# A change to a kernel

A Trainium2 kernel in Tile for eight cores. Each change is traced through the code before it is run; then its result is given, and at the end why.

## The inputs

From the reference program:

~~~python
kernel_name = 'mk_adj_preln_d1_adj_r2_1c4a02'
_drawn_inputs = setup_float32
def setup_float32(seed: int=0):
    np.random.seed(seed)
    _w = jnp.asarray
    def _rec_inputs():
        import jax
        import jax.numpy as jnp
        _gk = jax.random.key(0)
        x = 7.22e-05 + 1 * jax.random.normal(jax.random.fold_in(_gk, 1), (16, 512, 512), jnp.float32)
        _a = jax.random.bernoulli(jax.random.fold_in(_gk, 2), 0.03125, (16, 512, 512))
        _a = jnp.logical_or(_a, jnp.swapaxes(_a, -1, -2))
        _a = jnp.logical_or(_a, jnp.eye(512, dtype=bool))
        _af = _a.astype(jnp.float32)
        _af = _af * jax.random.uniform(jax.random.fold_in(_gk, 3), (16, 512, 512), jnp.float32, 0.05, 4.42607)
        adj = _af
        return (x, adj)
    x, adj = _rec_inputs()
    def _L0_gnn_setup():
        import jax, jax.numpy as jnp
        import numpy as np
        NUM_HEADS = 16
        key = jax.random.key(0)
        ks = jax.random.split(key, 7)
        B, N, D = (16, 256, 512)
        return {'x': jax.random.normal(ks[0], (B, N, D), dtype=jnp.float32), 'spatial_encoding': jax.random.normal(ks[1], (B, N, N), dtype=jnp.float32), 'edge_encoding': jax.random.normal(ks[2], (B, N, N), dtype=jnp.float32), 'Wq': jax.random.normal(ks[3], (D, D), dtype=jnp.float32) * D ** (-0.5), 'Wk': jax.random.normal(ks[4], (D, D), dtype=jnp.float32) * D ** (-0.5), 'Wv': jax.random.normal(ks[5], (D, D), dtype=jnp.float32) * D ** (-0.5), 'Wo': jax.random.normal(ks[6], (D, D), dtype=jnp.float32) * D ** (-0.5)}
    _L0_gnn_all = _L0_gnn_setup()
    _L0_gnn_in = {k: v for k, v in _L0_gnn_all.items() if k in ('Wq', 'Wk', 'Wv', 'Wo')}
    del _L0_gnn_all
    return {'x': x, 'adj': adj, 'L0_gnn_Wq': _L0_gnn_in['Wq'], 'L0_gnn_Wk': _L0_gnn_in['Wk'], 'L0_gnn_Wv': _L0_gnn_in['Wv'], 'L0_gnn_Wo': _L0_gnn_in['Wo']}
def setup_float32(seed=0):
    import zlib
    import numpy as np
    out = dict(_drawn_inputs(seed))
    spreads = {}
    factors = {'L0_gnn_Wq': 3.249, 'L0_gnn_Wk': 3.203}
    for name, (base, spread) in spreads.items():
        noise = np.random.default_rng([zlib.crc32(name.encode()), seed]).standard_normal(out[name].shape)
        drawn = base * np.exp(spread * noise) if base else spread * noise
        out[name] = jnp.asarray(drawn.astype(out[name].dtype))
    for name, factor in factors.items():
        out[name] = (out[name] * factor).astype(out[name].dtype)
    return out
def setup_inputs():
    return {k: jnp.asarray(v).astype(jnp.bfloat16) for k, v in setup_float32(0).items()}
~~~

## The kernel

This version passes the check below.

~~~python
import concourse.bass as bass
import concourse.mybir as mybir
import concourse.tile as tile
from concourse.libnrt import (
    PhysicalAddress,
    get_dma_mask_from_physical,
    logical_to_physical_core_id,
)
BF = mybir.dt.bfloat16
F32 = mybir.dt.float32
AF = mybir.ActivationFunctionType
ALU = mybir.AluOpType
ENG = mybir.EngineType
NB = 2
N = 512
D = 512
T = 4
G = 4
HPG = 4
HD = 32
SCALE = float(D) ** -0.5
EPS = 1e-5
def input_shard_spec():
    ax = ("core_a", "core_b", "hbm")
    return {"x": (ax, None, None), "adj": (ax, None, None)}
def kernel(tc, ins, outs):
    nc = tc.nc
    out = outs[0]
    x, adj = ins["x"], ins["adj"]
    wins = {k: ins["L0_gnn_W" + k] for k in "qkvo"}
    with (
        tc.sbuf_pool(name="const", bufs=1) as cp,
        tc.sbuf_pool(name="work", bufs=2) as wp,
        tc.psum_pool(name="ps", bufs=3) as ps,
    ):
        ident = cp.tile([128, 128], BF, name="ident")
        nc.gpsimd.memset(ident[:], 1.0)
        nc.gpsimd.affine_select(
            out=ident[:], in_=ident[:], compare_op=ALU.is_equal, fill=0.0,
            base=0, pattern=[[-1, 128]], channel_multiplier=1,
        )
        epsn = cp.tile([128, 1], F32, name="epsn")
        nc.gpsimd.memset(epsn[:], -0.5)
        chunks = [(0, 0, 4), (1, 0, 2), (1, 2, 2)]
        recv = [cp.tile([128, 7, L * D], BF, name=f"recv{i}") for i, (_, _, L) in enumerate(chunks)]
        xs = [cp.tile([128, T, D], BF, name=f"xs{b}") for b in range(NB)]
        an = [cp.tile([128, T, N], BF, name=f"an{b}") for b in range(NB)]
        wn = {k: cp.tile([128, 4, D], BF, name=f"wn_{k}", tag="wn", bufs=3) for k in "qkvo"}
        wt = {k: cp.tile([128, 4, D], BF, name=f"wt_{k}") for k in "qkvo"}
        def load_x(b, eng):
            for h in range(2):
                eng.dma_start(
                    out=xs[b][:, 2 * h:2 * h + 2, :],
                    in_=x[b].rearrange("(p t) d -> p t d", t=T)[:, 2 * h:2 * h + 2, :],
                )
        def load_w(k, eng):
            for h in range(2):
                eng.dma_start(
                    out=wn[k][:, 2 * h:2 * h + 2, :],
                    in_=wins[k].rearrange("(c p) d -> p c d", p=128)[:, 2 * h:2 * h + 2, :],
                )
        def load_adj(b, eng):
            eng.dma_start(out=an[b][:], in_=adj[b].rearrange("(p t) m -> p t m", t=T))
        load_x(0, nc.sync)
        load_w("q", nc.scalar)
        load_w("k", nc.sync)
        load_adj(0, nc.sync)
        load_w("v", nc.scalar)
        load_x(1, nc.sync)
        load_adj(1, nc.sync)
        load_w("o", nc.sync)
        va = [cp.tile([128, T, 16, HD + 1], BF, name=f"va{b}") for b in range(NB)]
        for b in range(NB):
            nc.gpsimd.memset(va[b][:, :, :, HD:HD + 1], 1.0)
        hT = [cp.tile([128, 4, N], BF, name=f"hT{b}", tag="hy", bufs=3) for b in range(NB)]
        ET = [cp.tile([128, T, N], BF, name=f"ET{b}") for b in range(NB)]
        qT = [[cp.tile([128, N], BF, name=f"qT{b}{g}") for g in range(G)] for b in range(NB)]
        kT = [[cp.tile([128, N], BF, name=f"kT{b}{g}") for g in range(G)] for b in range(NB)]
        osb = [cp.tile([128, T, D], BF, name=f"osb{b}") for b in range(NB)]
        oT = [[cp.tile([128, N], BF, name=f"oT{b}{g}") for g in range(G)] for b in range(NB)]
        ysb = [cp.tile([128, T, D], BF, name=f"y{b}", tag="hy", bufs=3) for b in range(NB)]
        def m_tile(dt=F32):
            return ps.tile([128, 2048 // mybir.dt.size(dt)], dt, name="m", tag="m", bufs=2)
        def transpose4(dst, srcs):
            pt = m_tile(BF)
            for i, s in enumerate(srcs):
                nc.tensor.transpose(pt[:, i * 128:(i + 1) * 128], s, ident[:])
            return pt[:, :512].rearrange("p (a b) -> p a b", a=4)
        def w_t(k, eb, on_act=False):
            pt = transpose4(None, [wn[k][:, eb, dk * 128:(dk + 1) * 128] for dk in range(4)])
            if on_act:
                nc.scalar.copy(wt[k][:, :, eb * 128:(eb + 1) * 128], pt)
            else:
                nc.vector.tensor_copy(wt[k][:, :, eb * 128:(eb + 1) * 128], pt)
        def layernorm(b):
            xh = wp.tile([128, T, D], BF, name="xh", tag="xh", bufs=1)
            st = wp.tile([128, T, 6], F32, name="st")
            mv = wp.tile([128, T, 2], F32, name="mv")
            rs = wp.tile([128, T], F32, name="rs")
            ve = wp.tile([128, T], F32, name="ve")
            nb = wp.tile([128, T], F32, name="nb")
            for t in range(T):
                nc.vector.bn_stats(st[:, t, :], xs[b][:, t, :])
            for t in range(T):
                nc.vector.bn_aggr(mv[:, t, :], st[:, t, :])
            nc.vector.tensor_scalar(ve[:], mv[:, :, 1], EPS, None, ALU.add)
            nc.gpsimd.tensor_tensor(rs[:], ve[:], epsn[:].to_broadcast([128, T]), ALU.pow)
            nc.vector.scalar_tensor_tensor(
                out=nb[:], in0=mv[:, :, 0], scalar=-1.0, in1=rs[:], op0=ALU.mult, op1=ALU.mult
            )
            for t in range(T):
                nc.gpsimd.tensor_scalar(
                    xh[:, t, :], xs[b][:, t, :], rs[:, t:t + 1], nb[:, t:t + 1], ALU.mult, ALU.add
                )
            for t in range(T):
                pt = transpose4(None, [xh[:, t, dk * 128:(dk + 1) * 128] for dk in range(4)])
                nc.vector.tensor_scalar(hT[b][:, :, t * 128:(t + 1) * 128], pt, 0.0, None, ALU.max)
        def adj_t(b, t):
            cols = an[b][:].rearrange("p t (q u) -> p t u q", u=T)
            pt = transpose4(None, [cols[:, tt, t, :] for tt in range(T)])
            nc.scalar.activation(
                ET[b][:, t, :].rearrange("p (a c) -> p a c", a=4), pt, AF.Exp, scale=2.0
            )
        def qk(b, g):
            for k, dst in (("q", qT), ("k", kT)):
                pm = m_tile()
                for dk in range(4):
                    nc.tensor.matmul(
                        pm[:], lhsT=wt[k][:, dk, g * 128:(g + 1) * 128], rhs=hT[b][:, dk, :],
                        start=dk == 0, stop=dk == 3,
                    )
                if k == "q":
                    nc.vector.tensor_scalar(dst[b][g][:], pm[:], SCALE, None, ALU.mult)
                else:
                    nc.vector.tensor_copy(dst[b][g][:], pm[:])
        def v_proj(b, t):
            pm = m_tile()
            for dk in range(4):
                nc.tensor.matmul(
                    pm[:], lhsT=hT[b][:, dk, t * 128:(t + 1) * 128], rhs=wt["v"][:, dk, :],
                    start=dk == 0, stop=dk == 3,
                )
            nc.vector.tensor_copy(
                va[b][:, t, :, :HD], pm[:].rearrange("p (h d) -> p h d", d=HD)
            )
        def scores(b, g, t0, L):
            W = 128 * L
            per = 512 // W
            P = [wp.tile([128, T, 2, W], BF, name="P", tag="P", bufs=4) for _ in range(2)]
            for u in range(T // per):
                for pair in range(2):
                    S = ps.tile([128, 2, 512], F32, name="S", tag="S", bufs=3)
                    with tc.high_priority():
                        for j in range(2):
                            h4 = pair * 2 + j
                            r = slice(h4 * HD, (h4 + 1) * HD)
                            for i in range(per):
                                mt = u * per + i
                                nc.tensor.matmul(
                                    S[:, j, i * W:(i + 1) * W],
                                    lhsT=kT[b][g][r, mt * 128:(mt + 1) * 128],
                                    rhs=qT[b][g][r, t0 * 128:t0 * 128 + W],
                                    start=True, stop=True, tile_position=(h4 * HD, 0),
                                )
                        pe = wp.tile([128, 2, per, W], BF, name="pe", tag="pe", bufs=4)
                        nc.scalar.activation(
                            pe[:], S[:].rearrange("p j (i w) -> p j i w", w=W), AF.Exp
                        )
                    for j in range(2):
                        nc.vector.tensor_tensor(
                            P[pair][:, u * per:(u + 1) * per, j, :],
                            pe[:, j, :, :],
                            ET[b][:, u * per:(u + 1) * per, t0 * 128:t0 * 128 + W],
                            ALU.mult,
                        )
            return P
        def pv(b, g, t0, L, P):
            for pair in range(2):
                om = m_tile()
                ov = om[:, :L * 2 * (HD + 1)].rearrange("p (l j c) -> p l j c", l=L, j=2)
                for l in range(L):
                    for j in range(2):
                        h = g * HPG + pair * 2 + j
                        for mt in range(T):
                            nc.tensor.matmul(
                                ov[:, l, j, :],
                                lhsT=P[pair][:, mt, j, l * 128:(l + 1) * 128],
                                rhs=va[b][:, mt, h, :],
                                start=mt == 0, stop=mt == T - 1,
                            )
                rec = wp.tile([128, L, 2, 1], F32, name="rec", tag="rec", bufs=4)
                nc.vector.reciprocal(rec[:], ov[:, :, :, HD:HD + 1])
                h0 = (g * HPG + pair * 2) * HD
                nc.vector.tensor_tensor(
                    osb[b][:, t0:t0 + L, h0:h0 + 2 * HD].rearrange("p l (j c) -> p l j c", j=2),
                    ov[:, :, :, :HD], rec[:].to_broadcast([128, L, 2, HD]), ALU.mult,
                )
            pt = m_tile(BF)
            for l in range(L):
                nc.tensor.transpose(
                    pt[:, l * 128:(l + 1) * 128],
                    osb[b][:, t0 + l, g * 128:(g + 1) * 128], ident[:],
                )
            nc.vector.tensor_copy(oT[b][g][:, t0 * 128:(t0 + L) * 128], pt[:, :L * 128])
        def out_proj(b, t):
            pm = m_tile()
            for g in range(G):
                nc.tensor.matmul(
                    pm[:], lhsT=oT[b][g][:, t * 128:(t + 1) * 128], rhs=wt["o"][:, g, :],
                    start=g == 0, stop=g == G - 1,
                )
            nc.vector.tensor_tensor(ysb[b][:, t, :], pm[:], xs[b][:, t, :], ALU.add)
        with tc.collective(
            replica_groups=[list(range(8))], shared_outs=[r[:] for r in recv], sems=len(chunks)
        ) as cc:
            def exchange(ci):
                b, t0, L = chunks[ci]
                mine = ysb[b][:, t0:t0 + L, :].rearrange("p t d -> p (t d)")
                for arm in tc.SwitchCoreId([ENG.Pool, ENG.SP], n=128):
                    lead = arm.logical - arm.logical % 8
                    root = logical_to_physical_core_id(lead, arm.node_id_4)
                    if arm.logical == lead:
                        total = 0
                        for r in range(1, 8):
                            other = logical_to_physical_core_id(lead + r, arm.node_id_4)
                            total += bin(get_dma_mask_from_physical(other, root)).count("1")
                        rows = out.rearrange("(r b) (p t) d -> r b p t d", b=NB, t=T)
                        nc.sync.dma_start(
                            out=rows[0, b, :, t0:t0 + L, :], in_=ysb[b][:, t0:t0 + L, :]
                        )
                        if ci == 0:
                            cc.wait_entry_barrier(synchronizes=[])
                        cc.wait_inc(cc.sems[ci], total, acquire=[recv[ci][:]])
                        for r in range(1, 8):
                            nc.sync.dma_start(
                                out=rows[r, b, :, t0:t0 + L, :],
                                in_=recv[ci][:, r - 1, :].rearrange("p (t d) -> p t d", t=L),
                            )
                    else:
                        pa = PhysicalAddress.from_phys(root, node_id=arm.node_id_4)
                        cc.remote_dma(
                            recv[ci][:, arm.logical - lead - 1, :], mine,
                            remote_sem=cc.sems[ci], pid=pa.pnc, routing_id=pa.rid,
                            dma_engine_mask=get_dma_mask_from_physical(int(arm) % 128, root),
                        )
            w_t("q", 0, True)
            w_t("k", 0, True)
            layernorm(0)
            qk(0, 0)
            for t in range(T):
                adj_t(0, t)
            for eb in range(4):
                w_t("v", eb, True)
            steps = [(0, g, 0, 4) for g in range(G)]
            for t0, L in ((0, 2), (2, 2)):
                steps += [(1, g, t0, L) for g in range(G)]
            pend = None
            for si, (b, g, t0, L) in enumerate(steps):
                P = scores(b, g, t0, L)
                if si == 0:
                    for t in range(T):
                        v_proj(0, t)
                if si < 3:
                    w_t("q", si + 1)
                    w_t("k", si + 1)
                    qk(0, si + 1)
                if si == 1:
                    layernorm(1)
                    for t in range(T):
                        adj_t(1, t)
                if si == 2:
                    for eb in range(4):
                        w_t("o", eb)
                if si == 3:
                    qk(1, 0)
                    for t in range(T):
                        v_proj(1, t)
                if 4 <= si < 7:
                    qk(1, si - 3)
                if pend is not None:
                    pv(*pend[1], pend[0])
                    pb, pg, pt0, pL = pend[1]
                    if pg == G - 1:
                        for t in range(pt0, pt0 + pL):
                            out_proj(pb, t)
                        exchange(chunks.index((pb, pt0, pL)))
                pend = (P, (b, g, t0, L))
            pv(*pend[1], pend[0])
            pb, pg, pt0, pL = pend[1]
            for t in range(pt0, pt0 + pL):
                out_proj(pb, t)
            exchange(len(chunks) - 1)
~~~

## The check

Each version is built for the chip and then run in the instruction-level simulator with its race detector on. The run must end, and the outputs must be finite and agree with the reference within bounds. A version can fail by a data race, a semaphore race, a deadlock, NaN or inf, wrong values, a read of memory that it has not written, or a refusal by the build. The simulator fills memory that was never written with NaN and refuses most reads of bytes that still belong to an earlier tile. Tile gives a tile its slot at its first write; tiles of one tag take their slots in the order in which the code first writes them, while other ready work may be reordered; a deadlock over slots is found when the kernel is built.

## Change 1, to the kernel above

~~~diff
--- before.py
+++ after.py
@@ -39,36 +39,37 @@
             out=ident[:], in_=ident[:], compare_op=ALU.is_equal, fill=0.0,
             base=0, pattern=[[-1, 128]], channel_multiplier=1,
         )
-        epsn = cp.tile([128, 1], F32, name="epsn")
-        nc.gpsimd.memset(epsn[:], -0.5)
+        epst = cp.tile([128, 1], F32, name="epst")
+        nc.gpsimd.memset(epst[:], EPS)
         chunks = [(0, 0, 4), (1, 0, 2), (1, 2, 2)]
         recv = [cp.tile([128, 7, L * D], BF, name=f"recv{i}") for i, (_, _, L) in enumerate(chunks)]
         xs = [cp.tile([128, T, D], BF, name=f"xs{b}") for b in range(NB)]
         an = [cp.tile([128, T, N], BF, name=f"an{b}") for b in range(NB)]
         wn = {k: cp.tile([128, 4, D], BF, name=f"wn_{k}", tag="wn", bufs=3) for k in "qkvo"}
         wt = {k: cp.tile([128, 4, D], BF, name=f"wt_{k}") for k in "qkvo"}
-        def load_x(b, eng):
-            for h in range(2):
-                eng.dma_start(
-                    out=xs[b][:, 2 * h:2 * h + 2, :],
-                    in_=x[b].rearrange("(p t) d -> p t d", t=T)[:, 2 * h:2 * h + 2, :],
-                )
-        def load_w(k, eng):
-            for h in range(2):
-                eng.dma_start(
-                    out=wn[k][:, 2 * h:2 * h + 2, :],
-                    in_=wins[k].rearrange("(c p) d -> p c d", p=128)[:, 2 * h:2 * h + 2, :],
-                )
+        def load_x(b, ts, eng):
+            eng.dma_start(
+                out=xs[b][:, ts, :], in_=x[b].rearrange("(p t) d -> p t d", t=T)[:, ts, :]
+            )
+        def load_w(k, cs, eng):
+            eng.dma_start(
+                out=wn[k][:, cs, :], in_=wins[k].rearrange("(c p) d -> p c d", p=128)[:, cs, :]
+            )
         def load_adj(b, eng):
             eng.dma_start(out=an[b][:], in_=adj[b].rearrange("(p t) m -> p t m", t=T))
-        load_x(0, nc.sync)
-        load_w("q", nc.scalar)
-        load_w("k", nc.sync)
+        load_x(0, slice(0, 1), nc.sync)
+        load_x(0, slice(1, 2), nc.scalar)
+        load_x(0, slice(2, 3), nc.sync)
+        load_x(0, slice(3, 4), nc.scalar)
+        load_w("q", slice(0, 1), nc.sync)
+        load_w("k", slice(0, 1), nc.scalar)
         load_adj(0, nc.sync)
-        load_w("v", nc.scalar)
-        load_x(1, nc.sync)
+        load_w("q", slice(1, 4), nc.sync)
+        load_w("k", slice(1, 4), nc.sync)
+        load_w("v", slice(0, 4), nc.sync)
+        load_x(1, slice(0, 4), nc.sync)
         load_adj(1, nc.sync)
-        load_w("o", nc.sync)
+        load_w("o", slice(0, 4), nc.sync)
         va = [cp.tile([128, T, 16, HD + 1], BF, name=f"va{b}") for b in range(NB)]
         for b in range(NB):
             nc.gpsimd.memset(va[b][:, :, :, HD:HD + 1], 1.0)
@@ -81,58 +82,63 @@
         ysb = [cp.tile([128, T, D], BF, name=f"y{b}", tag="hy", bufs=3) for b in range(NB)]
         def m_tile(dt=F32):
             return ps.tile([128, 2048 // mybir.dt.size(dt)], dt, name="m", tag="m", bufs=2)
-        def transpose4(dst, srcs):
+        def transpose_n(srcs):
             pt = m_tile(BF)
             for i, s in enumerate(srcs):
                 nc.tensor.transpose(pt[:, i * 128:(i + 1) * 128], s, ident[:])
-            return pt[:, :512].rearrange("p (a b) -> p a b", a=4)
-        def w_t(k, eb, on_act=False):
-            pt = transpose4(None, [wn[k][:, eb, dk * 128:(dk + 1) * 128] for dk in range(4)])
-            if on_act:
-                nc.scalar.copy(wt[k][:, :, eb * 128:(eb + 1) * 128], pt)
-            else:
-                nc.vector.tensor_copy(wt[k][:, :, eb * 128:(eb + 1) * 128], pt)
+            n = len(srcs)
+            return pt[:, :n * 128].rearrange("p (a b) -> p a b", a=n)
+        def evac(dst, src, on_act):
+            with tc.high_priority():
+                if on_act:
+                    nc.scalar.copy(dst, src)
+                else:
+                    nc.vector.tensor_copy(dst, src)
+        def w_t(k, eb, on_act=True):
+            pt = transpose_n([wn[k][:, eb, dk * 128:(dk + 1) * 128] for dk in range(4)])
+            evac(wt[k][:, :, eb * 128:(eb + 1) * 128], pt, on_act)
+        xh = [None, None]
         def layernorm(b):
-            xh = wp.tile([128, T, D], BF, name="xh", tag="xh", bufs=1)
+            xh[b] = wp.tile([128, T, D], BF, name="xh", tag="xh", bufs=1)
             st = wp.tile([128, T, 6], F32, name="st")
             mv = wp.tile([128, T, 2], F32, name="mv")
+            ln = wp.tile([128, T], F32, name="ln")
             rs = wp.tile([128, T], F32, name="rs")
-            ve = wp.tile([128, T], F32, name="ve")
-            nb = wp.tile([128, T], F32, name="nb")
             for t in range(T):
                 nc.vector.bn_stats(st[:, t, :], xs[b][:, t, :])
             for t in range(T):
                 nc.vector.bn_aggr(mv[:, t, :], st[:, t, :])
-            nc.vector.tensor_scalar(ve[:], mv[:, :, 1], EPS, None, ALU.add)
-            nc.gpsimd.tensor_tensor(rs[:], ve[:], epsn[:].to_broadcast([128, T]), ALU.pow)
-            nc.vector.scalar_tensor_tensor(
-                out=nb[:], in0=mv[:, :, 0], scalar=-1.0, in1=rs[:], op0=ALU.mult, op1=ALU.mult
-            )
+            nc.scalar.activation(ln[:], mv[:, :, 1], AF.Ln, bias=epst[:])
+            nc.scalar.activation(rs[:], ln[:], AF.Exp, scale=-0.5)
             for t in range(T):
-                nc.gpsimd.tensor_scalar(
-                    xh[:, t, :], xs[b][:, t, :], rs[:, t:t + 1], nb[:, t:t + 1], ALU.mult, ALU.add
-                )
-            for t in range(T):
-                pt = transpose4(None, [xh[:, t, dk * 128:(dk + 1) * 128] for dk in range(4)])
+                nc.vector.tensor_scalar(
+                    xh[b][:, t, :], xs[b][:, t, :], mv[:, t, 0:1], rs[:, t:t + 1],
+                    ALU.subtract, ALU.mult,
+                )
+        def h_t(b, t):
+            pt = transpose_n([xh[b][:, t, dk * 128:(dk + 1) * 128] for dk in range(4)])
+            with tc.high_priority():
                 nc.vector.tensor_scalar(hT[b][:, :, t * 128:(t + 1) * 128], pt, 0.0, None, ALU.max)
         def adj_t(b, t):
             cols = an[b][:].rearrange("p t (q u) -> p t u q", u=T)
-            pt = transpose4(None, [cols[:, tt, t, :] for tt in range(T)])
-            nc.scalar.activation(
-                ET[b][:, t, :].rearrange("p (a c) -> p a c", a=4), pt, AF.Exp, scale=2.0
-            )
-        def qk(b, g):
-            for k, dst in (("q", qT), ("k", kT)):
-                pm = m_tile()
-                for dk in range(4):
-                    nc.tensor.matmul(
-                        pm[:], lhsT=wt[k][:, dk, g * 128:(g + 1) * 128], rhs=hT[b][:, dk, :],
-                        start=dk == 0, stop=dk == 3,
-                    )
+            pt = transpose_n([cols[:, tt, t, :] for tt in range(T)])
+            with tc.high_priority():
+                nc.scalar.activation(
+                    ET[b][:, t, :].rearrange("p (a c) -> p a c", a=4), pt, AF.Exp, scale=2.0
+                )
+        def qk(k, b, g):
+            dst = (qT if k == "q" else kT)[b][g]
+            pm = m_tile()
+            for dk in range(4):
+                nc.tensor.matmul(
+                    pm[:], lhsT=wt[k][:, dk, g * 128:(g + 1) * 128], rhs=hT[b][:, dk, :],
+                    start=dk == 0, stop=dk == 3,
+                )
+            with tc.high_priority():
                 if k == "q":
-                    nc.vector.tensor_scalar(dst[b][g][:], pm[:], SCALE, None, ALU.mult)
+                    nc.vector.tensor_scalar(dst[:], pm[:], SCALE, None, ALU.mult)
                 else:
-                    nc.vector.tensor_copy(dst[b][g][:], pm[:])
+                    nc.vector.tensor_copy(dst[:], pm[:])
         def v_proj(b, t):
             pm = m_tile()
             for dk in range(4):
@@ -140,68 +146,66 @@
                     pm[:], lhsT=hT[b][:, dk, t * 128:(t + 1) * 128], rhs=wt["v"][:, dk, :],
                     start=dk == 0, stop=dk == 3,
                 )
-            nc.vector.tensor_copy(
-                va[b][:, t, :, :HD], pm[:].rearrange("p (h d) -> p h d", d=HD)
-            )
-        def scores(b, g, t0, L):
+            evac(va[b][:, t, :, :HD], pm[:].rearrange("p (h d) -> p h d", d=HD), True)
+        Ps = {}
+        def visit(b, g, t0, L, u):
             W = 128 * L
             per = 512 // W
-            P = [wp.tile([128, T, 2, W], BF, name="P", tag="P", bufs=4) for _ in range(2)]
-            for u in range(T // per):
+            P = wp.tile([128, HPG, per, W], BF, name="P", tag="P", bufs=10)
+            Ps[b, g, t0, u] = P
+            S = [ps.tile([128, 2, 512], F32, name="S", tag="S", bufs=3) for _ in range(2)]
+            with tc.high_priority():
+                for i in range(per):
+                    mt = u * per + i
+                    for h4 in range(HPG):
+                        r = slice(h4 * HD, (h4 + 1) * HD)
+                        nc.tensor.matmul(
+                            S[h4 // 2][:, h4 % 2, i * W:(i + 1) * W],
+                            lhsT=kT[b][g][r, mt * 128:(mt + 1) * 128],
+                            rhs=qT[b][g][r, t0 * 128:t0 * 128 + W],
+                            start=True, stop=True, tile_position=(h4 * HD, 0),
+                        )
                 for pair in range(2):
-                    S = ps.tile([128, 2, 512], F32, name="S", tag="S", bufs=3)
-                    with tc.high_priority():
-                        for j in range(2):
-                            h4 = pair * 2 + j
-                            r = slice(h4 * HD, (h4 + 1) * HD)
-                            for i in range(per):
-                                mt = u * per + i
-                                nc.tensor.matmul(
-                                    S[:, j, i * W:(i + 1) * W],
-                                    lhsT=kT[b][g][r, mt * 128:(mt + 1) * 128],
-                                    rhs=qT[b][g][r, t0 * 128:t0 * 128 + W],
-                                    start=True, stop=True, tile_position=(h4 * HD, 0),
-                                )
-                        pe = wp.tile([128, 2, per, W], BF, name="pe", tag="pe", bufs=4)
-                        nc.scalar.activation(
-                            pe[:], S[:].rearrange("p j (i w) -> p j i w", w=W), AF.Exp
+                    nc.scalar.activation(
+                        P[:, 2 * pair:2 * pair + 2, :, :],
+                        S[pair][:].rearrange("p j (i w) -> p j i w", w=W), AF.Exp,
+                    )
+        def bias(b, g, t0, L, u):
+            W = 128 * L
+            per = 512 // W
+            P = Ps[b, g, t0, u]
+            e = ET[b][:, u * per:(u + 1) * per, t0 * 128:t0 * 128 + W]
+            nc.vector.tensor_tensor(
+                P[:], P[:], e.unsqueeze(1).to_broadcast([128, HPG, per, W]), ALU.mult
+            )
+        def pv(b, g, t0, L, pair):
+            per = 4 // L
+            om = m_tile()
+            ov = om[:, :L * 2 * (HD + 1)].rearrange("p (l j c) -> p l j c", l=L, j=2)
+            for l in range(L):
+                for j in range(2):
+                    h4 = pair * 2 + j
+                    for mt in range(T):
+                        nc.tensor.matmul(
+                            ov[:, l, j, :],
+                            lhsT=Ps[b, g, t0, mt // per][:, h4, mt % per, l * 128:(l + 1) * 128],
+                            rhs=va[b][:, mt, g * HPG + h4, :],
+                            start=mt == 0, stop=mt == T - 1,
                         )
-                    for j in range(2):
-                        nc.vector.tensor_tensor(
-                            P[pair][:, u * per:(u + 1) * per, j, :],
-                            pe[:, j, :, :],
-                            ET[b][:, u * per:(u + 1) * per, t0 * 128:t0 * 128 + W],
-                            ALU.mult,
-                        )
-            return P
-        def pv(b, g, t0, L, P):
-            for pair in range(2):
-                om = m_tile()
-                ov = om[:, :L * 2 * (HD + 1)].rearrange("p (l j c) -> p l j c", l=L, j=2)
-                for l in range(L):
-                    for j in range(2):
-                        h = g * HPG + pair * 2 + j
-                        for mt in range(T):
-                            nc.tensor.matmul(
-                                ov[:, l, j, :],
-                                lhsT=P[pair][:, mt, j, l * 128:(l + 1) * 128],
-                                rhs=va[b][:, mt, h, :],
-                                start=mt == 0, stop=mt == T - 1,
-                            )
-                rec = wp.tile([128, L, 2, 1], F32, name="rec", tag="rec", bufs=4)
+            rec = wp.tile([128, L, 2, 1], F32, name="rec", tag="rec", bufs=4)
+            h0 = (g * HPG + pair * 2) * HD
+            with tc.high_priority():
                 nc.vector.reciprocal(rec[:], ov[:, :, :, HD:HD + 1])
-                h0 = (g * HPG + pair * 2) * HD
                 nc.vector.tensor_tensor(
                     osb[b][:, t0:t0 + L, h0:h0 + 2 * HD].rearrange("p l (j c) -> p l j c", j=2),
                     ov[:, :, :, :HD], rec[:].to_broadcast([128, L, 2, HD]), ALU.mult,
                 )
-            pt = m_tile(BF)
-            for l in range(L):
-                nc.tensor.transpose(
-                    pt[:, l * 128:(l + 1) * 128],
-                    osb[b][:, t0 + l, g * 128:(g + 1) * 128], ident[:],
-                )
-            nc.vector.tensor_copy(oT[b][g][:, t0 * 128:(t0 + L) * 128], pt[:, :L * 128])
+        def o_t(b, g, t0, L):
+            pt = transpose_n([osb[b][:, t0 + l, g * 128:(g + 1) * 128] for l in range(L)])
+            with tc.high_priority():
+                nc.vector.tensor_copy(
+                    oT[b][g][:, t0 * 128:(t0 + L) * 128].rearrange("p (a c) -> p a c", a=L), pt
+                )
         def out_proj(b, t):
             pm = m_tile()
             for g in range(G):
@@ -209,7 +213,8 @@
                     pm[:], lhsT=oT[b][g][:, t * 128:(t + 1) * 128], rhs=wt["o"][:, g, :],
                     start=g == 0, stop=g == G - 1,
                 )
-            nc.vector.tensor_tensor(ysb[b][:, t, :], pm[:], xs[b][:, t, :], ALU.add)
+            with tc.high_priority():
+                nc.vector.tensor_tensor(ysb[b][:, t, :], pm[:], xs[b][:, t, :], ALU.add)
         with tc.collective(
             replica_groups=[list(range(8))], shared_outs=[r[:] for r in recv], sems=len(chunks)
         ) as cc:
@@ -243,50 +248,65 @@
                             remote_sem=cc.sems[ci], pid=pa.pnc, routing_id=pa.rid,
                             dma_engine_mask=get_dma_mask_from_physical(int(arm) % 128, root),
                         )
-            w_t("q", 0, True)
-            w_t("k", 0, True)
-            layernorm(0)
-            qk(0, 0)
-            for t in range(T):
-                adj_t(0, t)
-            for eb in range(4):
-                w_t("v", eb, True)
-            steps = [(0, g, 0, 4) for g in range(G)]
-            for t0, L in ((0, 2), (2, 2)):
-                steps += [(1, g, t0, L) for g in range(G)]
-            pend = None
-            for si, (b, g, t0, L) in enumerate(steps):
-                P = scores(b, g, t0, L)
-                if si == 0:
-                    for t in range(T):
-                        v_proj(0, t)
-                if si < 3:
-                    w_t("q", si + 1)
-                    w_t("k", si + 1)
-                    qk(0, si + 1)
-                if si == 1:
-                    layernorm(1)
-                    for t in range(T):
-                        adj_t(1, t)
-                if si == 2:
-                    for eb in range(4):
-                        w_t("o", eb)
-                if si == 3:
-                    qk(1, 0)
-                    for t in range(T):
-                        v_proj(1, t)
-                if 4 <= si < 7:
-                    qk(1, si - 3)
-                if pend is not None:
-                    pv(*pend[1], pend[0])
-                    pb, pg, pt0, pL = pend[1]
-                    if pg == G - 1:
-                        for t in range(pt0, pt0 + pL):
-                            out_proj(pb, t)
-                        exchange(chunks.index((pb, pt0, pL)))
-                pend = (P, (b, g, t0, L))
-            pv(*pend[1], pend[0])
-            pb, pg, pt0, pL = pend[1]
-            for t in range(pt0, pt0 + pL):
-                out_proj(pb, t)
-            exchange(len(chunks) - 1)
+            fill = {
+                0: [("at", 0, 0), ("at", 0, 1), ("wt", "q", 1), ("wt", "k", 1)],
+                1: [("at", 0, 2), ("at", 0, 3), ("q", 0, 1)],
+                2: [("k", 0, 1), ("wt", "v", 0), ("wt", "v", 1)],
+                3: [("wt", "v", 2), ("wt", "v", 3), ("v", 0, 0)],
+                4: [("v", 0, 1), ("wt", "q", 2), ("wt", "k", 2)],
+                5: [("v", 0, 2), ("v", 0, 3)],
+                6: [("pv", 0, 0, 0, 4, 0), ("q", 0, 2)],
+                7: [("pv", 0, 0, 0, 4, 1), ("k", 0, 2), ("ot", 0, 0, 0, 4)],
+                8: [("wt", "q", 3), ("wt", "k", 3), ("ln", 1)],
+                9: [("pv", 0, 1, 0, 4, 0), ("q", 0, 3)],
+                10: [("pv", 0, 1, 0, 4, 1), ("k", 0, 3), ("ot", 0, 1, 0, 4)],
+                11: [("ht", 1, 0), ("ht", 1, 1), ("at", 1, 0), ("at", 1, 1)],
+                12: [("ht", 1, 2), ("ht", 1, 3), ("at", 1, 2), ("at", 1, 3)],
+                13: [("pv", 0, 2, 0, 4, 0), ("pv", 0, 2, 0, 4, 1)],
+                14: [("q", 1, 0), ("wt", "o", 0), ("wt", "o", 1), ("ot", 0, 2, 0, 4)],
+                15: [("k", 1, 0), ("wt", "o", 2), ("wt", "o", 3)],
+                16: [("q", 1, 1), ("v", 1, 0)],
+                17: [("k", 1, 1), ("pv", 0, 3, 0, 4, 0)],
+                18: [("q", 1, 2), ("pv", 0, 3, 0, 4, 1)],
+                19: [("k", 1, 2), ("ot", 0, 3, 0, 4), ("v", 1, 1)],
+                20: [("q", 1, 3), ("v", 1, 2)],
+                21: [("k", 1, 3), ("v", 1, 3)],
+                22: [("op", 0, 0), ("pv", 1, 0, 0, 2, 0), ("pv", 1, 0, 0, 2, 1)],
+                23: [("op", 0, 1), ("op", 0, 2), ("ot", 1, 0, 0, 2)],
+                24: [("op", 0, 3), ("ex", 0), ("pv", 1, 1, 0, 2, 0), ("pv", 1, 1, 0, 2, 1)],
+                25: [("pv", 1, 2, 0, 2, 0), ("pv", 1, 2, 0, 2, 1), ("ot", 1, 1, 0, 2)],
+                26: [("pv", 1, 3, 0, 2, 0), ("pv", 1, 3, 0, 2, 1), ("ot", 1, 2, 0, 2)],
+                27: [("ot", 1, 3, 0, 2), ("op", 1, 0)],
+                28: [("op", 1, 1), ("ex", 1), ("pv", 1, 0, 2, 2, 0), ("pv", 1, 0, 2, 2, 1)],
+                29: [("ot", 1, 0, 2, 2)],
+                30: [("pv", 1, 1, 2, 2, 0), ("pv", 1, 1, 2, 2, 1)],
+                31: [("ot", 1, 1, 2, 2)],
+                32: [("pv", 1, 2, 2, 2, 0), ("pv", 1, 2, 2, 2, 1),
+                     ("ot", 1, 2, 2, 2), ("pv", 1, 3, 2, 2, 0), ("pv", 1, 3, 2, 2, 1),
+                     ("ot", 1, 3, 2, 2), ("op", 1, 2), ("op", 1, 3), ("ex", 2)],
+            }
+            ops = {
+                "wt": w_t, "at": adj_t, "ht": h_t, "v": v_proj, "pv": pv, "ot": o_t,
+                "op": out_proj, "ex": exchange, "ln": layernorm,
+                "q": lambda b, g: qk("q", b, g), "k": lambda b, g: qk("k", b, g),
+            }
+            visits = [(0, g, 0, 4, u) for g in range(G) for u in range(4)]
+            visits += [(1, g, t0, 2, u) for t0 in (0, 2) for g in range(G) for u in range(2)]
+            with tc.manual_schedule(engines={ENG.PE}):
+                warm = m_tile()
+                for _ in range(40):
+                    nc.tensor.matmul(warm[:, :128], lhsT=ident[:], rhs=ident[:], start=True, stop=True)
+                w_t("q", 0)
+                w_t("k", 0)
+                layernorm(0)
+                for t in range(T):
+                    h_t(0, t)
+                qk("q", 0, 0)
+                qk("k", 0, 0)
+                for i, v in enumerate(visits):
+                    visit(*v)
+                    for f in fill[i]:
+                        ops[f[0]](*f[1:])
+                    bias(*v)
+                for f in fill[32]:
+                    ops[f[0]](*f[1:])
~~~

### Trace

1. The diff, hunk by hunk.
- `epsn` (-0.5) becomes `epst` (EPS), still [128,1] F32.
- `load_x` and `load_w` take slices. The x0 quarters and first q/k chunks are spread over sync and scalar; the other loads go on sync. The buffers are `xs` and `wn` (tag wn, 3 slots).
- `transpose4` becomes `transpose_n`; `evac` is added; `w_t` defaults to ACT.
- `layernorm` uses ACT Ln/Exp and a DVE subtract/mult; `h_t` is split off; `xh` becomes a list.
- `qk` handles one of q/k per call; `v_proj` evacuates on ACT.
- `scores` becomes `visit` plus `bias`. Tag P goes from 4 to 10 slots with shape [128,4,per,W]; tag pe is gone.
- `pv` runs per pair, and `o_t` is split off.
- The driver becomes a `fill` table under `tc.manual_schedule(engines={ENG.PE})`, with 40 warm matmuls.

2. Loads. Does every byte of `xs[0]` and `wn` still get written? The x0 slices 0:1, 1:2, 2:3, 3:4 cover T=4. q and k get 0:1 and 1:4; v, o and x1 get 0:4. The slot order in tag wn is q, k, v, then o in v's slot. The o load waits for the last read of `wn["v"]`, `("wt", "v", 3)` in fill 3. The sync queue holds only exchanges behind that load, and everything up to fill 3 uses earlier loads. No cycle arises.

3. Layernorm. `nc.scalar.activation(ln[:], mv[:, :, 1], AF.Ln, bias=epst[:])` gives ln(var+1e-5), since ACTIVATE computes func(scale·in+bias). `epst` is memset by gpsimd under that name before this read. `AF.Exp, scale=-0.5` then gives (var+eps)^-0.5. The DVE op computes (x - mean)·rstd with pointer scalars `mv[:, t, 0:1]` and `rs[:, t:t + 1]`. The Trainium skill's VectorE page requires two pointer scalars to share a dtype; both are F32. The value equals the old x·rs + (-mean·rs), and the relu stays in `h_t`.

4. `xh` has one slot. `xh[1]` is first written by `("ln", 1)` in fill 8, while all four `h_t(0, t)` precede visit 0. `h_t(1, ·)` sits in fills 11 and 12, after it. The slot passes cleanly.

5. Score banks. S is [128,2,512] F32, or 4 KiB, so two banks per tile and six for three slots; m adds two, which makes eight. Could different row tiles write one bank, the collision the Trainium skill's PSUM page warns of? The target is `S[h4 // 2][:, h4 % 2, i * W:(i + 1) * W]`: h4=0 and 1 take the two banks of the first tile, h4=2 and 3 those of the second. Each bank sees one row position per visit. With per=2, i=0 and i=1 of one h4 share a bank from the same row tile. `start=True` on i=1 clears bits but not the finished i=0 data. A reused slot waits for its exp read.

6. The P tag. Each tile is 4·per·W = 2048 bf16 elements, 4 KiB; ten are 40 KiB. The old P (4×8 KiB) and pe (4×2 KiB) were also 40 KiB. Space is unchanged.

7. Can the ten P slots lock against the fixed PE order? Visit 10 takes visit 0's slot, whose last readers are pv(0,0) pairs 0 and 1 in fills 6 and 7. Visits 11 to 13 take slots 1 to 3, the same group. Visits 14-17 reuse 4-7, read in fills 9 and 10. Visits 18-21 reuse 8-11, read in fill 13. Visits 22-25 reuse 12-15, read in fills 17 and 18. Visits 26,27 reuse 16,17 (fill 22); 28,29 reuse 18,19 (fill 24); 30,31 reuse 20,21 (fill 25). Every releasing pv stands earlier in PE order than the visit.

8. Does each pv follow its biases? Bias i comes after fill i. Fill 6 needs biases 0-3; fill 9 needs 4-7; fill 13 needs 8-11; fill 17 needs 12-15. Fills 22, 24, 25, 26 need 16/17, 18/19, 20/21, 22/23. Fill 28 needs 24/25, fill 30 needs 26/27, and fill 32 needs 28-31. All are traced earlier, so the reads see multiplied values.

9. Bias inputs. Visit 0 needs ET[0] t=0 and visit 1 needs t=1, both from fill 0, which precedes bias 0. Visits 2 and 3 use t=2 and 3 from fill 1. ET[1] is complete in fill 12, before visit 16.

10. q, k, v. Group (0,1) for visit 4: weights in fill 0, q in 1, k in 2. (0,2) for visit 8: weights 4, then q 6 and k 7. (0,3) for visit 12: weights 8, then 9 and 10. (1,0) for visit 16: hT[1] in 11/12, then 14/15. (1,1): 16/17 before visit 18. (1,2): 18/19 before 20. (1,3): 20/21 before 22. The v weights finish in fill 3 before `("v", 0, 0)`; va[0] is complete in fill 5 before pv in 6. va[1] uses fills 16, 19, 20, 21, before pv in 22.

11. Output side. ot(0,·) in 7, 10, 14, 19 precede op(0,0) in 22; Wo is transposed in 14 and 15. op(0,3) and then ex 0 are in 24. ot(1,·,0) in 23, 25, 26, 27 precede op(1,0) in 27; op(1,1) and ex 1 are in 28. Fill 32 has the remaining pv, ot, op and ex 2 in dependency order. Tag hy: hT0, hT1, y0 fill three slots; y1 in fill 27 needs hT0 freed, last read by k(0,3) in fill 10.

12. `bias` as an operand: P is [128,4,per,W] in place, and `e.unsqueeze(1)` adds a zero-step dim of 4. That is three free dims, which the existing `osb` multiply also presents. Both inputs start at partition 0, so the quadrant hang condition does not arise. Input and output coincide exactly element for element. At L=2, `Ps[b, g, t0, mt // per][:, h4, mt % per, ...]` with per=2 maps mt=3 to u=1, i=1, matching the write `mt = u * per + i`.

13. Warm tile. It writes 128 columns of one m bank from `ident`, which gpsimd has filled, and is never read. The next use of that slot is another PE write on the same queue, whose matmuls start and finish in order. The m slots free through ACT or DVE evacuations that need no later PE work.

14. Exchange. Its body is unchanged and runs on Pool and SP; no later PE instruction reads what it writes. Its semaphores and totals are untouched. How `manual_schedule` treats the switch arms inside it is not printed.

15. Weighing: no fault is found. The riskiest new access is the exp write of visit 10 into a recycled P slot under a fixed PE order; `7: [("pv", 0, 0, 0, 4, 1), ...]` closes it. A pass is the forecast, with residual doubt over the unprinted builder calls.

Verdict before the run: it passes the check (chance of passing: 84 in 100).

### Result

The version passed the check.

## Why change 1 passed

A near version read memory that it had not written, or went out of bounds:

~~~text
concourse.bass_interp.WorkerFailure: Worker process crashed during simulation: 1 (exit code 1), 2 (exit code 1), 3 (exit code 1), 4 (exit code 1), 5 (exit code 1), 6 (exit code 1), 7 (exit code 1), 8 (exit code 1)
Worker 1 raised RuntimeError: Attempt to read data for sbuf tensor ET0_142 (id: 27) accessed memory that's uninitialized
(The other workers' errors are in this exception's `raised`, and on stderr.)
~~~

From that version to this one:

~~~diff
--- before.py
+++ after.py
@@ -171,4 +171,8 @@
                         S[pair][:].rearrange("p j (i w) -> p j i w", w=W), AF.Exp,
                     )
+        def bias(b, g, t0, L, u):
+            W = 128 * L
+            per = 512 // W
+            P = Ps[b, g, t0, u]
             e = ET[b][:, u * per:(u + 1) * per, t0 * 128:t0 * 128 + W]
             nc.vector.tensor_tensor(
@@ -277,5 +281,6 @@
                 29: [("ot", 1, 0, 2, 2)],
                 30: [("pv", 1, 1, 2, 2, 0), ("pv", 1, 1, 2, 2, 1)],
-                31: [("ot", 1, 1, 2, 2), ("pv", 1, 2, 2, 2, 0), ("pv", 1, 2, 2, 2, 1),
+                31: [("ot", 1, 1, 2, 2)],
+                32: [("pv", 1, 2, 2, 2, 0), ("pv", 1, 2, 2, 2, 1),
                      ("ot", 1, 2, 2, 2), ("pv", 1, 3, 2, 2, 0), ("pv", 1, 3, 2, 2, 1),
                      ("ot", 1, 3, 2, 2), ("op", 1, 2), ("op", 1, 3), ("ex", 2)],
@@ -303,2 +308,5 @@
                     for f in fill[i]:
                         ops[f[0]](*f[1:])
+                    bias(*v)
+                for f in fill[32]:
+                    ops[f[0]](*f[1:])
~~~

The easiest place to break is the first read of `ET[0]`. In this schedule `visit(0, 0, 0, 4, 0)` runs before fill 0, and fill 0 holds `("at", 0, 0)` and `("at", 0, 1)`, which write slices t=0 and t=1. With L=4, per=1, so visit 0 needs slice 0.

The multiply that reads `ET` sits in `bias`, and the loop calls `bias(*v)` after the fills of the same index. So `adj_t(0, 0)` is written in the code ahead of bias 0, and Tile orders the read after that write. Slices 2 and 3 come from fill 1, ahead of biases 2 and 3. `ET[1]` is complete in fill 12, ahead of visit 16.

The near version kept the `e = ET[b]...` multiply at the end of `visit`. Its visit 0 therefore read slice 0 with no earlier write in program order, and nothing could make the read wait. The message, uninitialized data in `ET0_142`, names that buffer; visit 0 is the only reader of it traced ahead of its slice's write, since visit 1 already followed fill 0 and visits 2 and 3 followed fill 1.

The deciding rule comes from the code and the message: Tile's dependencies follow the traced order, so a read traced before its write gets no wait. In the kernel before change 1 all four `adj_t(0, t)` stood before the first `scores`. What a chip would return in the near version is not run.

The trace in hindsight. The forecast was right. Step 9 decided it: it places fill 0 ahead of bias 0 and names the slices each bias needs. Step 8 checked the other side, that each pv follows its biases. Step 14 left the switch arms under `manual_schedule` open as unprinted, and the pass settles that for the simulator. Step 15 ranked the recycled P slot of visit 10 as the riskiest access; the near version's run shows `ET[0]` at visit 0 to be the tighter place, with its writer only in the same fill.

To carry over. When work from a prologue is moved into fills between loop steps, check for each step that the fill writing its operand is traced before the reading instruction, beginning with the step whose writer sits in the fill of its own index.
